# Per-head value-bias columns staged by the Pool engine into a two-slot buffer for the attention-output evacuation

A Trainium2 kernel in raw Bass, reviewed for correctness before it was run.

## The reference

~~~python
import numpy as np
import jax
import jax.numpy as jnp
def _softmax(x, axis=-1):
    return jax.nn.softmax(x, axis=axis)
def _gelu(x):
    return jax.nn.gelu(x, approximate=True)
def _silu(x):
    return jax.nn.silu(x)
def _sigmoid(x):
    return jax.nn.sigmoid(x)
def _layernorm(x, axis=-1, eps=1e-05):
    m = jnp.mean(x, axis=axis, keepdims=True)
    v = jnp.var(x, axis=axis, keepdims=True)
    return (x - m) / jnp.sqrt(v + eps)
def _scatter_add(tgt, idx, src, axis=0):
    return tgt.at[idx].add(src)
def _segment_sum(src, seg, n):
    return jax.ops.segment_sum(src, seg, n)
kernel_name = 'mk_flamingo_gated_d1_seqx_r8_f0e491'
def setup_inputs(seed: int=0):
    np.random.seed(seed)
    _w = jnp.asarray
    def _rec_inputs():
        import jax
        import jax.numpy as jnp
        _rk = jax.random.key(seed)
        x = 7.22e-05 + 1 * jax.random.normal(jax.random.fold_in(_rk, 1), (4, 256, 256), jnp.float32)
        _lenS = 256 - jax.random.randint(jax.random.fold_in(_rk, 7), (4,), 0, max(1, 256 // 4) + 1, jnp.int32)
        _lenS2 = 256 - jax.random.randint(jax.random.fold_in(_rk, 8), (4,), 0, max(1, 256 // 4) + 1, jnp.int32)
        _ctx_512P = jax.random.normal(jax.random.fold_in(_rk, 11), (4, 16, 64), jnp.float32)
        _ctx_512c = jax.random.dirichlet(jax.random.fold_in(_rk, 511), 0.3 * jnp.ones((16,), jnp.float32), (4, 256))
        _ctx_512t = jnp.einsum('bsk,bkd->bsd', _ctx_512c, _ctx_512P)
        _ctx_512t = _ctx_512t * jax.lax.rsqrt(jnp.mean(jnp.square(_ctx_512t)) + 1e-12) * 0.953939
        ctx_512 = -0.000514642 + 1.00011 * (_ctx_512t + 0.3 * jax.random.normal(jax.random.fold_in(_rk, 611), (4, 256, 64), jnp.float32))
        _g = jax.random.normal(jax.random.fold_in(_rk, 9001), (2, 1), jnp.float32)
        _g = jnp.sign(_g) * jnp.maximum(jnp.abs(_g), 1.0) + (_g == 0) * 1.0
        g_xattn = _g[0]
        g_ffn = _g[1]
        return (x, ctx_512, g_xattn, g_ffn)
    x, ctx_512, g_xattn, g_ffn = _rec_inputs()
    def _L0_xattn_setup():
        import jax, jax.numpy as jnp
        import numpy as np
        N_HEADS = 16
        N_KV_HEADS = 4
        ROPE_THETA = 10000.0
        EPS = 1e-05
        def _rms_norm(x, w):
            var = jnp.mean(x * x, axis=-1, keepdims=True)
            return x * jax.lax.rsqrt(var + EPS) * w
        def _rope_sin_cos(T, head_dim, dtype):
            inv_freq = 1.0 / ROPE_THETA ** (jnp.arange(0, head_dim, 2, dtype=jnp.float32) / head_dim)
            t = jnp.arange(T, dtype=jnp.float32)
            freqs = jnp.outer(t, inv_freq)
            emb = jnp.concatenate([freqs, freqs], -1)
            return (jnp.sin(emb).astype(dtype)[None, None], jnp.cos(emb).astype(dtype)[None, None])
        def _rotate_half(x):
            h = x.shape[-1] // 2
            x1, x2 = (x[..., :h], x[..., h:])
            return jnp.concatenate([-x2, x1], axis=-1)
        key = jax.random.key(seed)
        ks = jax.random.split(key, 6)
        B, T, C = (2, 256, 256)
        Ckv = C // N_HEADS * N_KV_HEADS
        return {'q': jax.random.normal(ks[0], (B, T, C), jnp.float32), 'k': jax.random.normal(ks[1], (B, T, Ckv), jnp.float32), 'v': jax.random.normal(ks[2], (B, T, Ckv), jnp.float32), 'q_norm_w': jnp.ones((C,), jnp.float32), 'k_norm_w': jnp.ones((Ckv,), jnp.float32), 'w_out': jax.random.normal(ks[3], (C, C), jnp.float32) * C ** (-0.5)}
    _L0_xattn_all = _L0_xattn_setup()
    _L0_xattn_in = {k: v for k, v in _L0_xattn_all.items() if k in ('q_norm_w', 'k_norm_w', 'w_out')}
    del _L0_xattn_all
    def _L0_ffn_setup():
        import jax, jax.numpy as jnp
        import numpy as np
        import math
        B, S, D = (2, 256, 256)
        H, HD = (16, 128)
        E, I = (4, 256)
        TOP_K = 2
        ROPE_THETA = 10000.0
        def _layernorm(x, w, b):
            mu = jnp.mean(x, axis=-1, keepdims=True)
            var = jnp.mean(jnp.square(x - mu), axis=-1, keepdims=True)
            return (x - mu) * jax.lax.rsqrt(var + 1e-05) * w + b
        def _rotate_half(x):
            x1, x2 = jnp.split(x, 2, axis=-1)
            return jnp.concatenate((-x2, x1), axis=-1)
        def _attention(h, wq, bq, wk, bk, wv, bv, wo, bo):
            b, s, _ = h.shape
            q = (h @ wq + bq).reshape(b, s, H, HD).transpose(0, 2, 1, 3)
            k = (h @ wk + bk).reshape(b, s, H, HD).transpose(0, 2, 1, 3)
            v = (h @ wv + bv).reshape(b, s, H, HD).transpose(0, 2, 1, 3)
            inv_freq = 1.0 / ROPE_THETA ** (jnp.arange(0, HD, 2, dtype=jnp.float32) / HD)
            freqs = jnp.arange(s, dtype=jnp.float32)[:, None] * inv_freq[None, :]
            emb = jnp.concatenate((freqs, freqs), axis=-1)
            cos = jnp.cos(emb)[None, None]
            sin = jnp.sin(emb)[None, None]
            q = q * cos + _rotate_half(q) * sin
            k = k * cos + _rotate_half(k) * sin
            scores = jnp.einsum('bhqd,bhkd->bhqk', q, k) / math.sqrt(HD)
            causal = jnp.tril(jnp.ones((s, s), bool))
            scores = jnp.where(causal[None, None], scores, jnp.finfo(jnp.float32).min)
            probs = jax.nn.softmax(scores.astype(jnp.float32), axis=-1).astype(q.dtype)
            out = jnp.einsum('bhqk,bhkd->bhqd', probs, v)
            out = out.transpose(0, 2, 1, 3).reshape(b, s, H * HD)
            return out @ wo + bo
        def _moe(h, w_gate, we1, be1, we2, be2):
            b, s, d = h.shape
            x = h.reshape(-1, d)
            t = x.shape[0]
            raw = jax.nn.softmax(x @ w_gate, axis=-1)
            top_vals, top_idx = jax.lax.top_k(raw, TOP_K)
            w = jax.nn.softmax(top_vals, axis=-1)
            comb = jnp.zeros((t, E), x.dtype).at[jnp.arange(t)[:, None], top_idx].add(w)
            hmid = jax.nn.gelu(jnp.einsum('td,edi->tei', x, we1) + be1[None], approximate=False)
            eout = jnp.einsum('tei,eid->ted', hmid, we2) + be2[None]
            out = jnp.einsum('te,ted->td', comb, eout)
            return out.reshape(b, s, d)
        key = jax.random.key(seed)
        ks = jax.random.split(key, 20)
        s = 0.02
        p = {'hidden_states': jax.random.normal(ks[0], (B, S, D), jnp.float32), 'wq': jax.random.normal(ks[1], (D, H * HD), jnp.float32) * s, 'bq': jnp.zeros((H * HD,), jnp.float32), 'wk': jax.random.normal(ks[2], (D, H * HD), jnp.float32) * s, 'bk': jnp.zeros((H * HD,), jnp.float32), 'wv': jax.random.normal(ks[3], (D, H * HD), jnp.float32) * s, 'bv': jnp.zeros((H * HD,), jnp.float32), 'wo': jax.random.normal(ks[4], (H * HD, D), jnp.float32) * s, 'bo': jnp.zeros((D,), jnp.float32), 'ln1_w': jnp.ones((D,), jnp.float32), 'ln1_b': jnp.zeros((D,), jnp.float32), 'ln2_w': jnp.ones((D,), jnp.float32), 'ln2_b': jnp.zeros((D,), jnp.float32), 'w_gate': jax.random.normal(ks[5], (D, E), jnp.float32) * s, 'we1': jax.random.normal(ks[6], (E, D, I), jnp.float32) * s, 'be1': jnp.zeros((E, I), jnp.float32), 'we2': jax.random.normal(ks[7], (E, I, D), jnp.float32) * s, 'be2': jnp.zeros((E, D), jnp.float32)}
        return p
    _L0_ffn_all = _L0_ffn_setup()
    _L0_ffn_in = {k: v for k, v in _L0_ffn_all.items() if k in ('wq', 'bq', 'wk', 'bk', 'wv', 'bv', 'wo', 'bo', 'ln1_w', 'ln1_b', 'ln2_w', 'ln2_b', 'w_gate', 'we1', 'be1', 'we2', 'be2')}
    del _L0_ffn_all
    return {'x': x, 'ctx_512': ctx_512, 'g_xattn': g_xattn, 'g_ffn': g_ffn, 'L0_xattn_q_norm_w': _L0_xattn_in['q_norm_w'], 'L0_xattn_k_norm_w': _L0_xattn_in['k_norm_w'], 'L0_xattn_w_out': _L0_xattn_in['w_out'], 'L0_ffn_wq': _L0_ffn_in['wq'], 'L0_ffn_bq': _L0_ffn_in['bq'], 'L0_ffn_wk': _L0_ffn_in['wk'], 'L0_ffn_bk': _L0_ffn_in['bk'], 'L0_ffn_wv': _L0_ffn_in['wv'], 'L0_ffn_bv': _L0_ffn_in['bv'], 'L0_ffn_wo': _L0_ffn_in['wo'], 'L0_ffn_bo': _L0_ffn_in['bo'], 'L0_ffn_ln1_w': _L0_ffn_in['ln1_w'], 'L0_ffn_ln1_b': _L0_ffn_in['ln1_b'], 'L0_ffn_ln2_w': _L0_ffn_in['ln2_w'], 'L0_ffn_ln2_b': _L0_ffn_in['ln2_b'], 'L0_ffn_w_gate': _L0_ffn_in['w_gate'], 'L0_ffn_we1': _L0_ffn_in['we1'], 'L0_ffn_be1': _L0_ffn_in['be1'], 'L0_ffn_we2': _L0_ffn_in['we2'], 'L0_ffn_be2': _L0_ffn_in['be2']}
def reference(x, ctx_512, g_xattn, g_ffn, L0_xattn_q_norm_w, L0_xattn_k_norm_w, L0_xattn_w_out, L0_ffn_wq, L0_ffn_bq, L0_ffn_wk, L0_ffn_bk, L0_ffn_wv, L0_ffn_bv, L0_ffn_wo, L0_ffn_bo, L0_ffn_ln1_w, L0_ffn_ln1_b, L0_ffn_ln2_w, L0_ffn_ln2_b, L0_ffn_w_gate, L0_ffn_we1, L0_ffn_be1, L0_ffn_we2, L0_ffn_be2):
    import jax
    import jax.numpy as jnp
    def _L0_xattn_ref(q, k, v, q_norm_w, k_norm_w, w_out):
        import jax, jax.numpy as jnp
        import numpy as np
        N_HEADS = 16
        N_KV_HEADS = 4
        ROPE_THETA = 10000.0
        EPS = 1e-05
        def _rms_norm(x, w):
            var = jnp.mean(x * x, axis=-1, keepdims=True)
            return x * jax.lax.rsqrt(var + EPS) * w
        def _rope_sin_cos(T, head_dim, dtype):
            inv_freq = 1.0 / ROPE_THETA ** (jnp.arange(0, head_dim, 2, dtype=jnp.float32) / head_dim)
            t = jnp.arange(T, dtype=jnp.float32)
            freqs = jnp.outer(t, inv_freq)
            emb = jnp.concatenate([freqs, freqs], -1)
            return (jnp.sin(emb).astype(dtype)[None, None], jnp.cos(emb).astype(dtype)[None, None])
        def _rotate_half(x):
            h = x.shape[-1] // 2
            x1, x2 = (x[..., :h], x[..., h:])
            return jnp.concatenate([-x2, x1], axis=-1)
        B, T, C = q.shape
        hd = C // N_HEADS
        g = N_HEADS // N_KV_HEADS
        q = _rms_norm(q, q_norm_w)
        k = _rms_norm(k, k_norm_w)
        q = q.reshape(B, T, N_HEADS, hd).transpose(0, 2, 1, 3)
        k = k.reshape(B, T, N_KV_HEADS, hd).transpose(0, 2, 1, 3)
        v = v.reshape(B, T, N_KV_HEADS, hd).transpose(0, 2, 1, 3)
        sin, cos = _rope_sin_cos(T, hd, q.dtype)
        q = q * cos + _rotate_half(q) * sin
        k = k * cos + _rotate_half(k) * sin
        qg = q.reshape(B, N_KV_HEADS, g, T, hd)
        scale = 1.0 / jnp.sqrt(jnp.asarray(hd, q.dtype))
        scores = jnp.einsum('bgnqd,bgkd->bgnqk', qg, k) * scale
        causal = jnp.tril(jnp.ones((T, T), bool))
        scores = jnp.where(causal, scores, jnp.asarray(-1e+30, scores.dtype))
        attn = jax.nn.softmax(scores, axis=-1)
        out = jnp.einsum('bgnqk,bgkd->bgnqd', attn, v)
        out = out.reshape(B, N_HEADS, T, hd).transpose(0, 2, 1, 3).reshape(B, T, C)
        return out @ w_out.T
    def _L0_ffn_ref(hidden_states, wq, bq, wk, bk, wv, bv, wo, bo, ln1_w, ln1_b, ln2_w, ln2_b, w_gate, we1, be1, we2, be2):
        import jax, jax.numpy as jnp
        import numpy as np
        import math
        B, S, D = (2, 256, 256)
        H, HD = (16, 128)
        E, I = (4, 256)
        TOP_K = 2
        ROPE_THETA = 10000.0
        def _layernorm(x, w, b):
            mu = jnp.mean(x, axis=-1, keepdims=True)
            var = jnp.mean(jnp.square(x - mu), axis=-1, keepdims=True)
            return (x - mu) * jax.lax.rsqrt(var + 1e-05) * w + b
        def _rotate_half(x):
            x1, x2 = jnp.split(x, 2, axis=-1)
            return jnp.concatenate((-x2, x1), axis=-1)
        def _attention(h, wq, bq, wk, bk, wv, bv, wo, bo):
            b, s, _ = h.shape
            q = (h @ wq + bq).reshape(b, s, H, HD).transpose(0, 2, 1, 3)
            k = (h @ wk + bk).reshape(b, s, H, HD).transpose(0, 2, 1, 3)
            v = (h @ wv + bv).reshape(b, s, H, HD).transpose(0, 2, 1, 3)
            inv_freq = 1.0 / ROPE_THETA ** (jnp.arange(0, HD, 2, dtype=jnp.float32) / HD)
            freqs = jnp.arange(s, dtype=jnp.float32)[:, None] * inv_freq[None, :]
            emb = jnp.concatenate((freqs, freqs), axis=-1)
            cos = jnp.cos(emb)[None, None]
            sin = jnp.sin(emb)[None, None]
            q = q * cos + _rotate_half(q) * sin
            k = k * cos + _rotate_half(k) * sin
            scores = jnp.einsum('bhqd,bhkd->bhqk', q, k) / math.sqrt(HD)
            causal = jnp.tril(jnp.ones((s, s), bool))
            scores = jnp.where(causal[None, None], scores, jnp.finfo(jnp.float32).min)
            probs = jax.nn.softmax(scores.astype(jnp.float32), axis=-1).astype(q.dtype)
            out = jnp.einsum('bhqk,bhkd->bhqd', probs, v)
            out = out.transpose(0, 2, 1, 3).reshape(b, s, H * HD)
            return out @ wo + bo
        def _moe(h, w_gate, we1, be1, we2, be2):
            b, s, d = h.shape
            x = h.reshape(-1, d)
            t = x.shape[0]
            raw = jax.nn.softmax(x @ w_gate, axis=-1)
            top_vals, top_idx = jax.lax.top_k(raw, TOP_K)
            w = jax.nn.softmax(top_vals, axis=-1)
            comb = jnp.zeros((t, E), x.dtype).at[jnp.arange(t)[:, None], top_idx].add(w)
            hmid = jax.nn.gelu(jnp.einsum('td,edi->tei', x, we1) + be1[None], approximate=False)
            eout = jnp.einsum('tei,eid->ted', hmid, we2) + be2[None]
            out = jnp.einsum('te,ted->td', comb, eout)
            return out.reshape(b, s, d)
        a = _attention(_layernorm(hidden_states, ln1_w, ln1_b), wq, bq, wk, bk, wv, bv, wo, bo)
        h = hidden_states + a
        m = _moe(_layernorm(h, ln2_w, ln2_b), w_gate, we1, be1, we2, be2)
        return h + m
    x = x + jnp.tanh(g_xattn[0]) * _L0_xattn_ref(_layernorm(x, axis=-1), ctx_512, ctx_512, L0_xattn_q_norm_w, L0_xattn_k_norm_w, L0_xattn_w_out)
    x = x + jnp.tanh(g_ffn[0]) * _L0_ffn_ref(_layernorm(x, axis=-1), L0_ffn_wq, L0_ffn_bq, L0_ffn_wk, L0_ffn_bk, L0_ffn_wv, L0_ffn_bv, L0_ffn_wo, L0_ffn_bo, L0_ffn_ln1_w, L0_ffn_ln1_b, L0_ffn_ln2_w, L0_ffn_ln2_b, L0_ffn_w_gate, L0_ffn_we1, L0_ffn_be1, L0_ffn_we2, L0_ffn_be2)
    return x
_drawn_inputs = setup_inputs
def setup_inputs(seed=0):
    import zlib
    import numpy as np
    out = dict(_drawn_inputs(seed))
    spreads = {'L0_xattn_q_norm_w': (1.0, 0.2),
     'L0_xattn_k_norm_w': (1.0, 0.2),
     'L0_ffn_bq': (0.0, 0.469),
     'L0_ffn_bk': (0.0, 0.602),
     'L0_ffn_bv': (0.0, 0.1),
     'L0_ffn_bo': (0.0, 0.1),
     'L0_ffn_ln1_w': (1.0, 0.2),
     'L0_ffn_ln1_b': (0.0, 0.1),
     'L0_ffn_ln2_w': (1.0, 0.2),
     'L0_ffn_ln2_b': (0.0, 0.1),
     'L0_ffn_be1': (0.0, 0.1),
     'L0_ffn_be2': (0.0, 0.1)}
    factors = {}
    for name, (base, spread) in spreads.items():
        noise = np.random.default_rng([zlib.crc32(name.encode()), seed]).standard_normal(out[name].shape)
        drawn = base * np.exp(spread * noise) if base else spread * noise
        out[name] = jnp.asarray(drawn.astype(out[name].dtype))
    for name, factor in factors.items():
        out[name] = (out[name] * factor).astype(out[name].dtype)
    return out
~~~

## The kernel before

This version passed the check below.

Parts that the change does not touch are left out, as marked.

~~~python
from contextlib import ExitStack
import numpy as np
import concourse.bass as bass
from concourse import mybir
F32 = mybir.dt.float32
F32R = mybir.dt.float32r
BF16 = mybir.dt.bfloat16
I32 = mybir.dt.int32
ALU = mybir.AluOpType
ACT = mybir.ActivationFunctionType
AX = mybir.AxisListType
P = 128
B, S, D = 4, 256, 256
NT = B * S // P
KT = D // P
XH, XG, XD = 16, 4, 16
XS = 8
XP = 12
VP, VZ = 128, 96
H, HD = 16, 128
NP = H // 2
U = 2 * B
NU = NP * U
LEAD = 6
E, I, IT = 4, 256, 2
NE = E * IT
WE_CUT = (KT * E * I + NE * D) // NP
BIG = 1e30
EPS = 1e-5
RSQRT_SEED = 1597463007.0
C_ID, C_MASK, C_XCOS, C_XSIN, C_RCOSQ, C_RSINQ, C_RCOSK, C_RSINK, C_TIE = 0, 128, 384, 416, 448, 704, 960, 1216, 1472
C_END = 1488
B_BQ, B_BK, B_L1W, B_L1B, B_L2W, B_L2B, B_BE1, B_END = 0, 16, 32, 34, 36, 38, 40, 48
R_QW, R_KW, R_BO, R_GX, R_GF, R_END = 0, 256, 320, 576, 577, 578
W_Q, W_K, W_V = 0, 1, 2
def build_kernel(nc, x, ctx_in, cst, cols, rows, bv, wqkv, wo, w_out_t, w_gate, be2, we, out):
    with ExitStack() as stack:
        def sb(name, shape, dt=F32):
            return stack.enter_context(nc.sbuf_tensor(name, shape, dt))
        def ps(name, shape=(P, 512), dt=F32):
            return stack.enter_context(nc.psum_tensor(name, list(shape), dt))
        def sem(name):
            return stack.enter_context(nc.semaphore(name))
        x_sb = sb("x_sb", [P, NT, D])
        ctx_sb = sb("ctx_sb", [P, NT, 64])
        cst_sb = sb("cst_sb", [P, C_END])
        bf_sb = sb("bf_sb", [P, 256], BF16)
        cols_sb = sb("cols_sb", [P, B_END])
        rows_sb = sb("rows_sb", [P, R_END])
        q_room = sb("q_room", [P, H * HD])
        bv_cols = sb("bv_cols", [P, H])
        w_out_sb = sb("w_out_sb", [P, KT, D])
        w_gate_sb = sb("w_gate_sb", [P, KT, E])
        be2_sb = sb("be2_sb", [E, D])
        yacc = sb("yacc", [P, NT, D])
        hH = sb("hH", [P, KT, NT * P], F32R)
        hL = sb("hL", [P, KT, NT * P], F32R)
        mv = sb("mv", [P, NT, 2])
        bnst = sb("bnst", [P, NT, 6])
        small = sb("small", [P, 160])
        stg = sb("stg", [P, 3, KT, 256])
        stgo = sb("stgo", [P, 2, D])
        qk_parts = sb("qk_parts", [P, 2, 4 * KT * HD], F32R)
        wqkH = qk_parts[:, 0, :].rearrange("p (c k n) -> p c k n", c=4, k=KT)
        wqkL = qk_parts[:, 1, :].rearrange("p (c k n) -> p c k n", c=4, k=KT)
        wvH = sb("wvH", [P, KT, 256], F32R)
        wvL = sb("wvL", [P, KT, 256], F32R)
        woH = sb("woH", [P, 2, D], F32R)
        woL = sb("woL", [P, 2, D], F32R)
        qk_bias = sb("qk_bias", [P, 4])
# ... lines 71 to 74 left out
        QT = room[:, 0:4 * NT * P].rearrange("p (c n) -> p c n", c=4)
        V = sb("V", [P, NT, 256])
# ... lines 77 to 79 left out
        PR = sb("PR", [P, 2, 512])
        PTs = sb("PTs", [P, 2, 512])
        o_parts = sb("o_parts", [P, 2, 1024], F32R)
        oH = o_parts[:, 0, :].rearrange("p (m r n) -> p m r n", m=2, r=2)
        oL = o_parts[:, 1, :].rearrange("p (m r n) -> p m r n", m=2, r=2)
        weH = sb("weH", [P, 4096], F32R)
        weL = sb("weL", [P, 4096], F32R)
# ... lines 87 to 91 left out
        G = sb("G", [P, 2, 512])
        GH = o_parts[:, :, :].rearrange("p m (k n) -> p m k n", k=IT)
        GL = qk_parts[:, :, :].rearrange("p m (k n) -> p m k n", k=IT)
# ... lines 95 to 103 left out
        WC = sb("WC", [P, 2, 2, P])
        WS = sb("WS", [P, 2, 2, P])
# ... lines 106 to 110 left out
        WKC = sb("WKC", [P, 2, 64])
        WKS = sb("WKS", [P, 2, 64])
        kf = yacc[:, 0:2, :].rearrange("p t n -> p (t n)").rearrange("p (t n) -> p t n", t=NT)
        kf2 = yacc[:, 2:4, :].rearrange("p t n -> p (t n)").rearrange("p (t n) -> p t n", t=NT)
        kr = yacc[:, 4:6, :].rearrange("p t n -> p (t n)").rearrange("p (t n) -> p t n", t=NT)
        nh = sb("nh", [P, 2, D])
        hT = sm[:, :, :].rearrange("p a n -> p (a n)")[:, 0:512].rearrange("p (k n) -> p k n", k=KT)
        bank = [ps(f"bank{n}") for n in range(8)]
        S_B = bank[0:2]
        PT_B = bank[2:4]
        O_B = bank[4:6]
        ident = cst_sb[:, C_ID:C_ID + P]
        ident_bf = bf_sb[:, 0:P]
        mask_bf = bf_sb[:, P:2 * P]
        names = """d_x0 d_x1 d_x2 d_x3 d_ctx d_cst d_rope d_cols d_rows d_bv d_wout d_small d_wqkv d_wo d_we d_sw0 d_sw1 d_out
        bf_ready dve_seq pool_seq ssk_done wtab_ready va_ready qn_ready q_parts qpack_ready kpack_ready
        m6_pe m7_pe m6_free m7_free s_pe s_max s_exp pt_pe pt_copy_act pt_copy_dve pv_pe oT_ready o_pe o_done tanh_done
        nh_ready yacc_init hT_ready hH_ready h_ready we_half we_ready
        wqk_ready wqk_half wqk_bias wv_ready wv_half wo_ready wo_half b_recip c_gmax c_gexp c_gdiff chunk_pe chunk_sin chunk_cos rope_done
        b_s b_max b_exp b_norm b_pt b_ptcopy b_pv b_oH b_oL b_wo b_yadd v_pe v_ready
        c_nh c_tr c_hT c_hH c_h c_logit c_comb c_combT_pe c_combT c_be c_init c_mid c_gelu c_gH c_gL c_exp_pe c_acc c_fin"""
        s = {n: sem(n) for n in names.split()}
        def wait(eng, name, value):
            eng.wait_ge(s[name], value)
        x_v = x.rearrange("b (t p) d -> p (b t) d", p=P)
        ctx_v = ctx_in.rearrange("b (t p) d -> p (b t) d", p=P)
        out_v = out.rearrange("b (t p) d -> p (b t) d", p=P)
        def piece(k):
            g, j = divmod(k, 3)
            return (g, 0, [4 * g + n for n in range(4)]) if j == 0 else (g, 1, [4 * g + 2 * (j - 1) + n for n in range(2)])
        M6, M7 = [("Q", 0, 0, 0), ("Q", 0, 0, 1)], [("K", b) for b in range(B)]
        for b in range(B):
            M6 += [("Q", b, 1, 0), ("Q", b, 1, 1)] + ([("OT", b - 1)] if b else [])
            M6 += [("Q", b + 1, 0, 0), ("Q", b + 1, 0, 1)] if b + 1 < B else []
            M7 += [("PJ", b), ("NT", b)]
        M6 += [("OT", B - 1)]
        m6 = {e: n for n, e in enumerate(M6)}
        m7 = {e: n for n, e in enumerate(M7)}
        NPX = XP * B
        def copied_by_act(p):
            return p % 3 != 0
        def copier(p):
            by_act = [copied_by_act(n) for n in range(p + 1)]
            return ("pt_copy_act", sum(by_act)) if by_act[p] else ("pt_copy_dve", p + 1 - sum(by_act))
        def steps(eng, step, peeled=1):
            for j in range(U):
                step(0, j)
            with eng.Fori(1, NP - peeled) as i:
                for j in range(U):
                    step(i, j)
            for i in range(NP - peeled, NP):
                for j in range(U):
                    step(i, j)
            for j in range(4):
                step(NP, j)
        def unit(i, j, lag):
            if not isinstance(i, int):
                return True
            return 0 <= U * i + j - lag < NU
        def chunk_at(j):
            return (j + LEAD) % 4, (j + LEAD) // 4 % 2
        def v_event(i, j):
            return j % 2 == 1 and (not isinstance(i, int) or (i < NP and 2 < B * i + (j + 3) // 2 < B * NP))
        def pt_copy(eng, p):
            eng.wait_ge(s["pt_pe"], p + 1)
            if p >= 2:
                eng.wait_ge(s["pv_pe"], p - 1)
            copy = eng.tensor_copy if eng is nc.vector else eng.copy
            copy(PTs[:, p % 2, :], PT_B[p % 2][:, :]).then_inc(s[copier(p)[0]], 1)
        h2T = qk_room[:, :, :].rearrange("p a n -> p (a n)").rearrange("p (k n) -> p k n", k=KT)
        second_nh = (nh, on)
        def output_bank(m):
            return bank[5 if isinstance(m, int) and m == NU // 2 - 1 else 7]
        def out_bank(m, hf):
            return bank[(6, 2)[m % 2] + hf]
        bank_bf = [bank[n][:, :].bitcast(BF16) for n in (6, 7)]
        block = stack.enter_context(nc.Block())
        @block.sync
        def _(sp):
            for b in range(B):
                sp.dma_start(x_sb[:, 2 * b:2 * b + 2, :], x_v[:, 2 * b:2 * b + 2, :]).then_inc(s[f"d_x{b}"], 16)
                if b == 0:
                    sp.dma_start(cst_sb[:, 0:C_RCOSQ], cst[:, 0:C_RCOSQ]).then_inc(s["d_cst"], 16)
            sp.dma_start(cols_sb[:, :], cols).then_inc(s["d_cols"], 16)
            sp.dma_start(cst_sb[:, C_RCOSQ:C_END], cst[:, C_RCOSQ:C_END]).then_inc(s["d_rope"], 16)
            sp.dma_start(stg[:, :, :, :], wqkv[0]).then_inc(s["d_wqkv"], 16)
            sp.dma_start(stgo[:, :, :], wo[0]).then_inc(s["d_wo"], 16)
            sp.dma_start(w_out_sb[:, :, :], w_out_t).then_inc(s["d_wout"], 16)
            sp.dma_start(stge[:, :], we[0]).then_inc(s["d_we"], 16)
            sp.dma_start(w_gate_sb[:, :, :], w_gate).then_inc(s["d_small"], 16)
            sp.dma_start(be2_sb[:, :], be2).then_inc(s["d_small"], 16)
            sp.dma_start(bv_cols[:, :], bv.rearrange("o (h d) -> d (o h)", d=HD), allow_slow_non_contiguous=True).then_inc(s["d_bv"], 16)
            sp.wait_ge(s["wv_ready"], 1)
            sp.wait_ge(s["wqk_ready"], 4)
            sp.dma_start(stg[:, :, :, :], wqkv[1]).then_inc(s["d_wqkv"], 16)
            sp.wait_ge(s["wo_ready"], 1)
            sp.dma_start(stgo[:, :, :], wo[1]).then_inc(s["d_wo"], 16)
            def swap(n, q):
                sp.wait_ge(s["chunk_sin"], n + 1)
                sp.dma_start(qk_sw[0:64, q, :], qk_t[64:128, q, :]).then_inc(s[f"d_sw{q}"], 16)
                sp.dma_start(qk_sw[64:128, q, :], qk_t[0:64, q, :]).then_inc(s[f"d_sw{q}"], 16)
# ... lines 212 to 222 left out
        def _(pool):
# ... lines 224 to 232 left out
            for t in range(2):
                def table(col, heads):
                    return cst_sb[:, col + t * XD:col + (t + 1) * XD].unsqueeze(1).to_broadcast([P, heads, XD])
                w = rows_sb[:, R_KW:R_KW + 64].rearrange("p (h d) -> p h d", d=XD)
                c, sn = table(C_XCOS, 4), table(C_XSIN, 4)
# ... lines 238 to 275 left out
            def low_qk(c, p):
                r, k = divmod(c, 2)
                col = B_BQ + 16 * k + 2 * p + r
                pool.tensor_copy(qk_bias[:, c:c + 1], cols_sb[:, bass.ds(col, 1)]).then_inc(s["wqk_bias"], 1)
                pool.wait_ge(s["wqk_half"], 4 * p + c + 1)
                pool.tensor_tensor(wqkL[:, c], stg[:, k, :, r * HD:(r + 1) * HD], wqkH[:, c].bitcast(F32),
                                   ALU.subtract).then_inc(s["wqk_ready"], 1)
            def low_v(p):
                pool.wait_ge(s["wv_half"], p + 1)
                pool.tensor_tensor(wvL[:, :, :], stg[:, W_V, :, :], wvH[:, :, :].bitcast(F32), ALU.subtract).then_inc(s["wv_ready"], 1)
            def low_o(p):
                pool.wait_ge(s["wo_half"], p + 1)
                pool.tensor_tensor(woL[:, :, :], stgo[:, :, :], woH[:, :, :].bitcast(F32), ALU.subtract).then_inc(s["wo_ready"], 1)
            prep(0, 0)
            prep(0, 1)
# ... lines 291 to 303 left out
            for c in range(4):
                r, k = divmod(c, 2)
                pool.tensor_copy(wqkH[:, c], stg[:, k, :, r * HD:(r + 1) * HD]).then_inc(s["wqk_half"], 1)
                low_qk(c, 0)
            pool.tensor_copy(wvH[:, :, :], stg[:, W_V, :, :]).then_inc(s["wv_half"], 1)
            low_v(0)
            pool.wait_ge(s["d_wo"], 16)
            pool.tensor_copy(woH[:, :, :], stgo[:, :, :]).then_inc(s["wo_half"], 1)
            low_o(0)
            def hidden_low(b):
                pool.wait_ge(s["hH_ready"], b + 1)
                cut = slice(256 * b, 256 * (b + 1))
                pool.tensor_tensor(hL[:, :, cut], hT[:, :, :], hH[:, :, cut].bitcast(F32), ALU.subtract).then_inc(s["h_ready"], 1)
                pool.wait_ge(s["nh_ready"], b + 1)
                y = yacc[:, 2 * b:2 * b + 2, :]
                pool.tensor_tensor(y, y, rows_sb[:, R_BO:R_BO + D].unsqueeze(1).to_broadcast([P, 2, D]), ALU.add).then_inc(s["yacc_init"], 1)
            def rope_add(n, sw_count, q, c, g):
                pool.wait_ge(s["chunk_cos"], n + 1)
                pool.wait_ge(s[f"d_sw{q}"], sw_count)
                v = QT[:, c, 512 * g:512 * (g + 1)]
                pool.tensor_tensor(v, v, qk_sw[:, q, :], ALU.subtract).then_inc(s["rope_done"], 1)
            for b in range(B - 1):
                hidden_low(b)
            for n in range(LEAD):
                rope_add(n, 32 * (n // 2 + 1), n % 2, n % 4, n // 4)
                if n == 1:
                    hidden_low(B - 1)
            def step(i, j):
                more = not (isinstance(i, int) and i >= NP - 1)
                if more and j < 4:
                    low_qk(j, i + 1)
                if j == 3 and not (isinstance(i, int) and (i == 0 or i >= NP - 1)):
                    low_o(i)
                if more and j == 4:
                    low_v(i + 1)
                if j == 7 and not (isinstance(i, int) and i >= NP):
                    pool.wait_ge(s["we_half"], i + 1)
                    cut = bass.ds(WE_CUT * i, WE_CUT)
                    pool.tensor_tensor(weL[:, cut], stge[:, :], weH[:, cut].bitcast(F32), ALU.subtract).then_inc(s["we_ready"], 1)
                if j == 3 and isinstance(i, int) and i == NP - 1:
                    low_o(i)
                if unit(i, j, -LEAD):
                    c, g = chunk_at(j)
                    rope_add(U * i + j + LEAD, 32 * (4 * i + (j + LEAD) // 2 + 1), j % 2, c, g)
            steps(pool, step)
            def hidden_low2(b):
                pool.wait_ge(s["c_hH"], b + 1)
                cut = slice(256 * b, 256 * (b + 1))
# ... lines 352 to 363 left out
        def _(act):
# ... lines 365 to 389 left out
            for p in range(NPX):
# ... lines 391 to 398 left out
                for n, h in enumerate(heads):
                    ins = act.activation(PR[:, p % 2, n * width:(n + 1) * width], S_B[p % 2][:, n * width:(n + 1) * width],
                                         ACT.Exp, bias=nxm[:, p % 2, n:n + 1])
                ins.then_inc(s["s_exp"], 1)
                if k in (2, 3):
                    q_evac(b, 1, k - 2)
                if k == 5 and b:
                    o_evac(b - 1)
                if k in (7, 9) and b + 1 < B:
                    q_evac(b + 1, 0, (k - 7) // 2)
                if k == 4 and b >= 2:
                    h_high(b - 2)
                if p >= 5 and p % 3 == 2:
                    oT_evac((p - 5) // 3)
            for p in range(NPX - 2, NPX):
                if copied_by_act(p):
                    pt_copy(act, p)
            oT_evac(NPX // 3 - 1)
            h_high(B - 2)
            o_evac(B - 1)
            def v_out(m, b):
                act.wait_ge(s["v_pe"], m + 1)
                act.activation(V[:, 2 * b:2 * b + 2, :].rearrange("p t n -> p (t n)"), bank[6][:, :], ACT.Copy).then_inc(s["v_ready"], 1)
            def o_bias(i, j):
                if isinstance(i, int):
                    n = 2 * ((U * i + j - 2) // U) + j % 2
                    return bv_cols[:, n:n + 1]
                return bv_cols[:, bass.ds(2 * i + (j % 2 if j >= 2 else j - 2), 1)]
            v_out(0, 0)
            v_out(1, 1)
            h_high(B - 1)
            v_out(2, 2)
            def step(i, j):
                T = U * i + j
                q = j % 2
                more = not (isinstance(i, int) and i >= NP - 1)
                if unit(i, j, 0):
                    act.wait_ge(s["b_max"], T + 1)
                    if unit(i, j, 2):
                        act.wait_ge(s["b_pt"], T - 1)
                    for t in range(2):
                        a, e = ((0, P), (P, 3 * P))[t]
                        ins = act.activation(PR[:, q, a:e], sm[:, q, a:e], ACT.Exp, bias=nm[:, q, t:t + 1], scale=-1.0,
                                             accum_out=rs[:, q, t:t + 1])
                        ins.then_inc(s["b_exp"], 1)
                if unit(i, j, 1):
                    act.wait_ge(s["b_pt"], T)
                    if unit(i, j, 3):
                        act.wait_ge(s["b_pv"], T - 2)
                    act.activation(PTs[:, 1 - q, 0:384], bank[2][:, 0:384], ACT.Copy).then_inc(s["b_ptcopy"], 1)
                if unit(i, j, 2):
                    act.wait_ge(s["d_bv"], 16)
                    act.wait_ge(s["b_pv"], T - 1)
                    if unit(i, j, 6):
                        act.wait_ge(s["b_wo"], 4 * i + (j - 2) // 2 - 1)
                    act.activation(oH[:, ((j - 2) // 2) % 2, q, :], bank[3][:, 0:256], ACT.Identity, bias=o_bias(i, j)).then_inc(s["b_oH"], 1)
                m = (j + 2) // 2
                if j % 2 == 0 and (not isinstance(i, int) or (2 < B * i + m < B * NP)):
                    v_out(B * i + m, m % B)
                if more and j < 4:
                    if j == 0:
                        act.wait_ge(s["d_wqkv"], 16 * (i + 2))
                    act.wait_ge(s["chunk_pe"], U * i + j + 5)
                    r, k = divmod(j, 2)
                    act.activation(wqkH[:, j], stg[:, k, :, r * HD:(r + 1) * HD], ACT.Copy).then_inc(s["wqk_half"], 1)
                if j == 3 and not (isinstance(i, int) and (i == 0 or i >= NP)):
                    act.wait_ge(s["d_wo"], 16 * (i + 1))
                    act.wait_ge(s["b_wo"], 4 * i)
                    act.activation(woH[:, :, :], stgo[:, :, :], ACT.Copy).then_inc(s["wo_half"], 1)
                if more and j == 4:
                    act.wait_ge(s["v_pe"], 4 * i + 4)
                    act.activation(wvH[:, :, :], stg[:, W_V, :, :], ACT.Copy).then_inc(s["wv_half"], 1)
                if j == 0 and not (isinstance(i, int) and (i == 0 or i >= NP)):
                    act.wait_ge(s["we_ready"], i)
                    act.dma_start(stge[:, :], we[bass.ds(i, 1)].rearrange("a p n -> (a p) n")).then_inc(s["d_we"], 16)
                if j == 5 and not (isinstance(i, int) and (i == 0 or i >= NP - 1)):
                    act.wait_ge(s["wo_ready"], i + 1)
                    act.dma_start(stgo[:, :, :], wo[bass.ds(i + 1, 1)].rearrange("a p w n -> (a p) w n")).then_inc(s["d_wo"], 16)
                if j == 6 and not (isinstance(i, int) and i >= NP):
                    act.wait_ge(s["d_we"], 16 * (i + 1))
                    act.activation(weH[:, bass.ds(WE_CUT * i, WE_CUT)], stge[:, :], ACT.Copy).then_inc(s["we_half"], 1)
                if j == 6 and not (isinstance(i, int) and i >= NP - 2):
                    act.wait_ge(s["wqk_ready"], 4 * (i + 2))
                    act.wait_ge(s["wv_ready"], i + 2)
                    act.dma_start(stg[:, :, :, :], wqkv[bass.ds(i + 2, 1)].rearrange("a p w k n -> (a p) w k n")).then_inc(s["d_wqkv"], 16)
            steps(act, step, 2)
            def hidden_high2(b):
# ... lines 486 to 490 left out
            for n in range(2 * NE):
                if n in (2, 4):
                    hidden_high2(1 + n // 2)
                if n == 4:
                    act.wait_ge(s["c_gmax"], 1)
                    act.activation(gate[:, 64:96], gate[:, 32:64], ACT.Exp).then_inc(s["c_gexp"], 1)
                    act.wait_ge(s["c_gdiff"], 1)
                    act.activation(gate[:, 400:408], gate[:, 392:400], ACT.Exp).then_inc(s["c_gexp"], 1)
                c, m = divmod(n, NE)
                act.wait_ge(s["c_mid"], n + 1)
                if n >= 2:
                    act.wait_ge(s["c_gL"], n - 1)
                act.activation(G[:, n % 2, :], bank[n % 2][:, :], ACT.Gelu,
                               bias=cols_sb[:, B_BE1 + m:B_BE1 + m + 1]).then_inc(s["c_gelu"], 1)
                act.wait_ge(s["c_gelu"], n + 1)
                if n >= 4:
# ... lines 507 to 509 left out
        def _(dve):
# ... lines 511 to 518 left out
            def rsqrt_step(h, y, t, n):
                if n <= 2:
                    for c in range(n):
                        ins = dve.tensor_scalar(t[:, c:c + 1], y[:, c:c + 1], y[:, c:c + 1], h[:, c:c + 1], ALU.mult, ALU.mult)
                    link(ins)
                else:
                    link(dve.tensor_tensor(t, y, y, ALU.mult))
                    link(dve.tensor_tensor(t, t, h, ALU.mult))
# ... lines 527 to 530 left out
            SM = lambda a, n: small[:, a:a + n]
            q_scale = lambda n: 32 + n if n < 2 else 54 + n
            def stats(first, last):
                for t in range(first, last):
# ... lines 535 to 609 left out
            def residual(b, phase):
# ... lines 611 to 632 left out
                if phase == 5:
# ... lines 634 to 641 left out
                    ins.then_inc(s["nh_ready"], 1)
            def affine(b, dst, bank_n, w, bias):
                for k in range(KT):
                    ins = dve.tensor_scalar(dst[:, k, :], bank[bank_n][:, 256 * k:256 * (k + 1)], cols_sb[:, w + k:w + k + 1],
                                            cols_sb[:, bias + k:bias + k + 1], ALU.mult, ALU.add)
                return ins
            def hidden_t(b):
                dve.wait_ge(s["m7_pe"], m7["NT", b] + 1)
                if b == 0:
                    dve.wait_ge(s["d_cols"], 16)
                else:
                    dve.wait_ge(s["h_ready"], b)
                ins = affine(b, hT, 7, B_L1W, B_L1B)
# ... lines 655 to 657 left out
            for p in range(NPX):
# ... lines 659 to 663 left out
                dve.tensor_reduce(nxm[:, p % 2, 0:len(heads)], S_B[p % 2][:, :].rearrange("p (h n) -> p h n", h=len(heads)),
                                  AX.X, ALU.max, negate=True).then_inc(s["s_max"], 1)
                if p >= 2 and not copied_by_act(p - 2):
                    pt_copy(dve, p - 2)
                if p == 0:
# ... lines 669 to 683 left out
            for p in range(NPX - 2, NPX):
                if not copied_by_act(p):
                    pt_copy(dve, p)
            norm_out(NPX // 3 - 2)
            hidden_t(B - 2)
            norm_out(NPX // 3 - 1)
            def rope_part(out, q, c, col):
                return dve.scalar_tensor_tensor(out.rearrange("p (b t) -> p b t", b=2), O_B[q][:, :].rearrange("p (b t) -> p b t", b=2),
                                                qk_bias[:, c:c + 1], cst_sb[:, col:col + 256].unsqueeze(1).to_broadcast([P, 2, 256]),
                                                ALU.add, ALU.mult)
            def rope_sin(n, q, c, guard):
                dve.wait_ge(s["chunk_pe"], n + 1)
                if guard:
                    dve.wait_ge(s["rope_done"], n - 1)
                rope_part(qk_t[:, q, :], q, c, C_RSINK if c % 2 else C_RSINQ).then_inc(s["chunk_sin"], 1)
            def rope_cos(q, c, cols_):
                rope_part(QT[:, c, cols_], q, c, C_RCOSK if c % 2 else C_RCOSQ).then_inc(s["chunk_cos"], 1)
            groups = (slice(0, 512), slice(512, 1024))
            def rope(n):
                rope_sin(n, n % 2, n % 4, n >= 2)
                rope_cos(n % 2, n % 4, groups[n // 4])
            dve.wait_ge(s["d_rope"], 16)
            dve.wait_ge(s["wqk_bias"], 4)
            residual(B - 1, 0)
            residual(B - 1, 1)
# ... lines 709 to 727 left out
                    link(dve.tensor_scalar(v, mv[:, 2 * b:2 * b + n, 1], EPS, None, ALU.add))
                    rsqrt_seed(v, y, h)
                if 2 <= phase <= 4:
                    rsqrt_step(h, y, w, n)
                if phase == 5:
                    for t in range(n):
                        if b + t // 2 >= 2 and t % 2 == 0:
                            dve.wait_ge(s["c_tr"], b + t // 2 - 1)
                        ins = dve.tensor_scalar(second_nh[(b + t // 2) % 2][:, t % 2, :], yacc[:, 2 * b + t, :], mv[:, 2 * b + t, 0:1],
                                                y[:, t:t + 1], ALU.subtract, ALU.mult)
                        if t % 2:
                            ins.then_inc(s["c_nh"], 1)
            def second_t(b):
                dve.wait_ge(s["c_tr"], b + 1)
                affine(b, h2T[:, :, 256 * b:256 * (b + 1)], 4, B_L2W, B_L2B).then_inc(s["c_hT"], 1)
            def o_low(i, j):
                dve.wait_ge(s["b_oH"], U * i + j - 1)
                h = oH[:, ((j - 2) // 2) % 2, j % 2, :]
                if isinstance(i, int):
                    n = 2 * ((U * i + j - 2) // U) + j % 2
                    bias = bv_cols[:, n:n + 1]
                else:
                    bias = bv_cols[:, bass.ds(2 * i + (j % 2 if j >= 2 else j - 2), 1)]
                dve.scalar_tensor_tensor(oL[:, ((j - 2) // 2) % 2, j % 2, :], bank[3][:, 0:256], bias, h.bitcast(F32),
                                         ALU.add, ALU.subtract).then_inc(s["b_oL"], 1)
            def maxima(i, j):
                T, q = U * i + j, j % 2
                dve.wait_ge(s["b_s"], T + 1)
                if unit(i, j, 2):
                    dve.wait_ge(s["b_exp"], 2 * (T - 1))
                dve.memset(small[:, 111:112], 0.0)
                dve.tensor_tensor_reduce(sm[:, q, 0:P], S_B[q][:, 0:P], cst_sb[:, C_MASK + P:C_MASK + 256], 1.0, 3e38,
                                         ALU.add, ALU.min, nm[:, q, 0:1])
                dve.tensor_tensor_reduce(sm[:, q, P:3 * P], S_B[q][:, P:3 * P], cst_sb[:, C_MASK:C_MASK + 256], 1.0, 3e38,
                                         ALU.add, ALU.min, nm[:, q, 1:2]).then_inc(s["b_max"], 1)
            dve.wait_ge(s["h_ready"], B)
            maxima(0, 0)
            for n in range(4, LEAD):
                rope(n)
            dve.wait_ge(s["yacc_init"], B)
            while_exp = {61: [(0, 0)], 62: [(0, 1), (0, 2)], 63: [(0, 3)]}
            extra = {63: [(0, 4), (0, 5)],
                     64: [(1, 0), (1, 1)], 65: [(0, -1), (1, 2), (1, 3), (1, 4), (1, 5)], 66: [(1, -1)]}
            def step(i, j):
                T = U * i + j
                q = j % 2
                if unit(i, j, 0) and not (isinstance(i, int) and T == 0):
                    maxima(i, j)
                c, g = chunk_at(j)
                if unit(i, j, -LEAD):
                    if 2 <= j < 6:
                        dve.wait_ge(s["wqk_bias"], 4 * (i + 1) + j - 2 + 1)
                    rope_sin(T + LEAD, q, c, True)
                last = isinstance(i, int) and i == NP
                if unit(i, j, 2) and last:
                    o_low(i, j)
                if last:
                    for b, phase in extra.get(T, []):
                        second_t(b) if phase < 0 else second_norm(b, phase)
                if j % 2 == 1 and unit(i, j, 5):
                    m = (j - 5) // 2
# ... lines 789 to 791 left out
                    dve.tensor_tensor(y, y, output_bank(B * i + m)[:, :], ALU.add).then_inc(s["b_yadd"], 1)
                if isinstance(i, int):
                    for b, phase in while_exp.get(T, []):
                        second_norm(b, phase)
                if unit(i, j, 0):
                    dve.wait_ge(s["b_exp"], 2 * (T + 1))
                    dve.reciprocal(rs[:, q, :], rs[:, q, :]).then_inc(s["b_recip"], 1)
                    dve.wait_ge(s["b_recip"], T + 1)
                    dve.tensor_scalar(PR[:, q, 0:P], PR[:, q, 0:P], rs[:, q, 0:1], None, ALU.mult)
                    dve.tensor_scalar(PR[:, q, P:3 * P], PR[:, q, P:3 * P], rs[:, q, 1:2], None, ALU.mult).then_inc(s["b_norm"], 1)
                if unit(i, j, -LEAD):
                    rope_cos(q, c, groups[g])
                if unit(i, j, 2) and not last:
                    o_low(i, j)
                for b, phase in extra.get(T, []) if isinstance(i, int) and not last else []:
                    second_t(b) if phase < 0 else second_norm(b, phase)
            steps(dve, step)
            for phase in range(6):
# ... lines 810 to 816 left out
            link(dve.tensor_reduce(Gt(96, 8), V3(0), AX.X, ALU.max))
            dve.tensor_tensor(V3(32), V3(0), Gt(96, 8).unsqueeze(2).to_broadcast([P, NT, E]), ALU.subtract).then_inc(s["c_gmax"], 1)
            dve.wait_ge(s["c_gexp"], 1)
            link(dve.tensor_reduce(Gt(104, 8), V3(64), AX.X, ALU.add))
            link(dve.reciprocal(Gt(112, 8), Gt(104, 8)))
# ... lines 822 to 840 left out
            link(dve.tensor_reduce(Gt(384, 8), V3(216), AX.X, ALU.add))
            dve.tensor_tensor(Gt(392, 8), Gt(384, 8), Gt(376, 8), ALU.subtract).then_inc(s["c_gdiff"], 1)
            dve.wait_ge(s["c_gexp"], 2)
            link(dve.tensor_scalar(Gt(248, 8), Gt(400, 8), 1.0, None, ALU.add))
            link(dve.reciprocal(Gt(256, 8), Gt(248, 8)))
# ... lines 846 to 875 left out
        def _(pe):
# ... lines 877 to 990 left out
            def three(outp, pairs):
                n = 3 * len(pairs)
                m = 0
                for (aH, aL), (bH, bL) in pairs:
                    for l, r in ((aH, bL), (aL, bH), (aH, bH)):
                        ins = pe.matmul(outp, l, r, start=(m == 0), stop=(m == n - 1))
                        m += 1
                return ins
            def project_qk(n, q, c, g, guard):
                if guard:
                    pe.wait_ge(s["chunk_cos"], n - 1)
                cut = slice(512 * g, 512 * (g + 1))
                three(O_B[q][:, :], [((wqkH[:, c, k, :], wqkL[:, c, k, :]), (hH[:, k, cut], hL[:, k, cut])) for k in range(KT)]).then_inc(s["chunk_pe"], 1)
            def project_v(m, b, guard):
                if guard:
# ... lines 1006 to 1010 left out
            pe.wait_ge(s["h_ready"], 2)
            pe.wait_ge(s["wqk_ready"], 4)
            pe.wait_ge(s["oT_ready"], NPX // 3)
            project_qk(0, 0, 0, 0, False)
# ... lines 1015 to 1017 left out
            out_project(B - 1)
            pe.wait_ge(s["wv_ready"], 1)
            pe.wait_ge(s["m6_free"], len(M6))
            project_v(0, 0, False)
# ... lines 1022 to 1025 left out
            def scores(i, j):
                T = U * i + j
                b, r = j // 2, j % 2
                pe.wait_ge(s["rope_done"], U * i + 4 * (j // 4) + 2 * r + 2)
                if unit(i, j, 2):
                    pe.wait_ge(s["b_max"], T - 1)
# ... lines 1032 to 1041 left out
            def step(i, j):
                T = U * i + j
                q = j % 2
                early = isinstance(i, int) and (T == 0 or T > NU - LEAD)
                if unit(i, j, 0) and not early:
                    scores(i, j)
                if isinstance(i, int) and NU - LEAD <= T < NU - 1:
                    scores(*divmod(T + 1, U))
                if unit(i, j, -LEAD):
                    if 2 <= j < 6:
                        pe.wait_ge(s["wqk_ready"], 4 * (i + 1) + j - 2 + 1)
                    c, g = chunk_at(j)
                    project_qk(T + LEAD, q, c, g, True)
# ... lines 1055 to 1070 left out
                if v_event(i, j):
                    m = (j + 3) // 2
                    pe.wait_ge(s["wv_ready"], i + m // B + 1)
                    project_v(B * i + m, m % B, True)
                if j % 2 == 0 and unit(i, j, 4):
                    mo = (j - 4) // 2
                    pe.wait_ge(s["b_oL"], 8 * i + 2 * mo + 2)
                    pe.wait_ge(s["wo_ready"], i + mo // 4 + 1)
                    if not (isinstance(i, int) and (i == 0 and mo == 0 or B * i + mo == NU // 2 - 1)):
                        pe.wait_ge(s["b_yadd"], 4 * i + mo)
                    for t in range(2):
                        ins = three(output_bank(B * i + mo)[:, 256 * t:256 * (t + 1)],
                                    [((oH[:, mo % 2, r, t * P:(t + 1) * P], oL[:, mo % 2, r, t * P:(t + 1) * P]), (woH[:, r, :], woL[:, r, :])) for r in range(2)])
                    ins.then_inc(s["b_wo"], 1)
            def second_turn(b):
# ... lines 1086 to 1108 left out
            def expert_out(m):
# ... lines 1110 to 1113 left out
                for hf in range(2):
# ... lines 1115 to 1120 left out
                    ins.then_inc(s["c_exp_pe"], 1)
            pe.wait_ge(s["we_ready"], NP)
            for b in range(2):
                pe.wait_ge(s["c_h"], b + 1)
# ... lines 1125 to 1182 left out
def kernel(**inputs):
# ... lines 1184 to 1212 left out
    for name, v in arrays.items():
        args.append(nc.dram_tensor(name, v.shape, mybir.dt.from_np(v.dtype), kind="ExternalInput").ap())
    args.append(nc.dram_tensor("out_y", (B, S, D), F32, kind="ExternalOutput").ap())
# ... lines 1216 to 1219 left out
~~~

## The change

The attention-output evacuation on ScalarE and VectorE indexed `bv_cols` with a loop-dependent column on every unit. The change has Pool copy the two bias columns of the current head pair into a small `bv_pair` buffer, so both engines read a fixed address through `head_bias(j)`. Slot 0 serves units with `j >= 2`. Slot 1 holds the same pair for the two lagged units that fall in the next trip, and `bv_ready` announces each copy.

~~~diff
--- before.py
+++ after.py
@@ -48,8 +48,9 @@
         cols_sb = sb("cols_sb", [P, B_END])
         rows_sb = sb("rows_sb", [P, R_END])
         q_room = sb("q_room", [P, H * HD])
         bv_cols = sb("bv_cols", [P, H])
+        bv_pair = sb("bv_pair", [P, 2, 2])
         w_out_sb = sb("w_out_sb", [P, KT, D])
         w_gate_sb = sb("w_gate_sb", [P, KT, E])
         be2_sb = sb("be2_sb", [E, D])
         yacc = sb("yacc", [P, NT, D])
@@ -125,9 +126,9 @@
         names = """d_x0 d_x1 d_x2 d_x3 d_ctx d_cst d_rope d_cols d_rows d_bv d_wout d_small d_wqkv d_wo d_we d_sw0 d_sw1 d_out
         bf_ready dve_seq pool_seq ssk_done wtab_ready va_ready qn_ready q_parts qpack_ready kpack_ready
         m6_pe m7_pe m6_free m7_free s_pe s_max s_exp pt_pe pt_copy_act pt_copy_dve pv_pe oT_ready o_pe o_done tanh_done
         nh_ready yacc_init hT_ready hH_ready h_ready we_half we_ready
-        wqk_ready wqk_half wqk_bias wv_ready wv_half wo_ready wo_half b_recip c_gmax c_gexp c_gdiff chunk_pe chunk_sin chunk_cos rope_done
+        wqk_ready wqk_half wqk_bias wv_ready wv_half wo_ready wo_half b_recip c_gmax c_gexp c_gdiff chunk_pe chunk_sin chunk_cos rope_done bv_ready
         b_s b_max b_exp b_norm b_pt b_ptcopy b_pv b_oH b_oL b_wo b_yadd v_pe v_ready
         c_nh c_tr c_hT c_hH c_h c_logit c_comb c_combT_pe c_combT c_be c_init c_mid c_gelu c_gH c_gL c_exp_pe c_acc c_fin"""
         s = {n: sem(n) for n in names.split()}
         def wait(eng, name, value):
@@ -176,8 +177,10 @@
             if p >= 2:
                 eng.wait_ge(s["pv_pe"], p - 1)
             copy = eng.tensor_copy if eng is nc.vector else eng.copy
             copy(PTs[:, p % 2, :], PT_B[p % 2][:, :]).then_inc(s[copier(p)[0]], 1)
+        def head_bias(j):
+            return bv_pair[:, 0 if j >= 2 else 1, j % 2:j % 2 + 1]
         h2T = qk_room[:, :, :].rearrange("p a n -> p (a n)").rearrange("p (k n) -> p k n", k=KT)
         second_nh = (nh, on)
         def output_bank(m):
             return bank[5 if isinstance(m, int) and m == NU // 2 - 1 else 7]
@@ -323,14 +326,22 @@
                 v = QT[:, c, 512 * g:512 * (g + 1)]
                 pool.tensor_tensor(v, v, qk_sw[:, q, :], ALU.subtract).then_inc(s["rope_done"], 1)
             for b in range(B - 1):
                 hidden_low(b)
+            def head_biases(i, slot):
+                pool.tensor_copy(bv_pair[:, slot, :], bv_cols[:, bass.ds(2 * i, 2)]).then_inc(s["bv_ready"], 1)
+            pool.wait_ge(s["d_bv"], 16)
+            head_biases(0, 0)
             for n in range(LEAD):
                 rope_add(n, 32 * (n // 2 + 1), n % 2, n % 4, n // 4)
                 if n == 1:
                     hidden_low(B - 1)
             def step(i, j):
                 more = not (isinstance(i, int) and i >= NP - 1)
+                if j == 1 and not (isinstance(i, int) and (i == 0 or i >= NP)):
+                    head_biases(i, 0)
+                if j == 3 and not (isinstance(i, int) and i >= NP):
+                    head_biases(i, 1)
                 if more and j < 4:
                     low_qk(j, i + 1)
                 if j == 3 and not (isinstance(i, int) and (i == 0 or i >= NP - 1)):
                     low_o(i)
@@ -418,13 +429,8 @@
             o_evac(B - 1)
             def v_out(m, b):
                 act.wait_ge(s["v_pe"], m + 1)
                 act.activation(V[:, 2 * b:2 * b + 2, :].rearrange("p t n -> p (t n)"), bank[6][:, :], ACT.Copy).then_inc(s["v_ready"], 1)
-            def o_bias(i, j):
-                if isinstance(i, int):
-                    n = 2 * ((U * i + j - 2) // U) + j % 2
-                    return bv_cols[:, n:n + 1]
-                return bv_cols[:, bass.ds(2 * i + (j % 2 if j >= 2 else j - 2), 1)]
             v_out(0, 0)
             v_out(1, 1)
             h_high(B - 1)
             v_out(2, 2)
@@ -446,13 +452,14 @@
                     if unit(i, j, 3):
                         act.wait_ge(s["b_pv"], T - 2)
                     act.activation(PTs[:, 1 - q, 0:384], bank[2][:, 0:384], ACT.Copy).then_inc(s["b_ptcopy"], 1)
                 if unit(i, j, 2):
-                    act.wait_ge(s["d_bv"], 16)
+                    if j % 8 in (0, 2):
+                        act.wait_ge(s["bv_ready"], 2 * i + (1 if j == 2 else 0))
                     act.wait_ge(s["b_pv"], T - 1)
                     if unit(i, j, 6):
                         act.wait_ge(s["b_wo"], 4 * i + (j - 2) // 2 - 1)
-                    act.activation(oH[:, ((j - 2) // 2) % 2, q, :], bank[3][:, 0:256], ACT.Identity, bias=o_bias(i, j)).then_inc(s["b_oH"], 1)
+                    act.activation(oH[:, ((j - 2) // 2) % 2, q, :], bank[3][:, 0:256], ACT.Identity, bias=head_bias(j)).then_inc(s["b_oH"], 1)
                 m = (j + 2) // 2
                 if j % 2 == 0 and (not isinstance(i, int) or (2 < B * i + m < B * NP)):
                     v_out(B * i + m, m % B)
                 if more and j < 4:
@@ -742,14 +749,9 @@
                 affine(b, h2T[:, :, 256 * b:256 * (b + 1)], 4, B_L2W, B_L2B).then_inc(s["c_hT"], 1)
             def o_low(i, j):
                 dve.wait_ge(s["b_oH"], U * i + j - 1)
                 h = oH[:, ((j - 2) // 2) % 2, j % 2, :]
-                if isinstance(i, int):
-                    n = 2 * ((U * i + j - 2) // U) + j % 2
-                    bias = bv_cols[:, n:n + 1]
-                else:
-                    bias = bv_cols[:, bass.ds(2 * i + (j % 2 if j >= 2 else j - 2), 1)]
-                dve.scalar_tensor_tensor(oL[:, ((j - 2) // 2) % 2, j % 2, :], bank[3][:, 0:256], bias, h.bitcast(F32),
+                dve.scalar_tensor_tensor(oL[:, ((j - 2) // 2) % 2, j % 2, :], bank[3][:, 0:256], head_bias(j), h.bitcast(F32),
                                          ALU.add, ALU.subtract).then_inc(s["b_oL"], 1)
             def maxima(i, j):
                 T, q = U * i + j, j % 2
                 dve.wait_ge(s["b_s"], T + 1)
~~~

## The check

The check is the build for the chip, then a run in the instruction-level simulator with its race detector on. The run must end, and the outputs must be finite and agree with the reference within bounds. The ways it can end:

A. it passes
B. a data race: two accesses to the same memory (SBUF, PSUM or DRAM) that nothing orders, a PSUM bank conflict among them
C. a semaphore race: a wait that different increments can meet, or an increment or clear that is not ordered with a wait and can change what the wait sees
D. deadlock or hang: instructions wait on each other for ever, whether the build finds the cycle, the simulator stops, or the run times out
E. NaN or inf turns up in an output or on the way
F. wrong values: finite, but they differ from the reference by more than the check allows
G. a read of memory that was never written or still holds another tile's data, or an access out of bounds
H. the build refuses the kernel: no space, an operand or instruction that the hardware rules do not allow, or a check of the builder such as low-precision accumulation
I. the chip stops the program with an error

## The review, before the run

**Values and layout.** The evacuation runs two units behind. In trip `i`, `j >= 2` belongs to pair `i` and `j < 2` to pair `i-1`. `head_bias` picks slot 0 or slot 1 accordingly, and column `j % 2` is the head. Slot 1 is written with pair `i` at (i,3) and used at (i+1,0) and (i+1,1). Shapes are [P,2] to [P,2]. For unit (7,1) the old code gave column 13, and pair 6, column 1 agrees.

**Counts of `bv_ready`.** Pool is the only incrementer: 1 in the prologue, 2 at (0,3), then 2i+1 at (i,1) and 2i+2 at (i,3). ACT waits for 2i at j=0 and 2i+1 at j=2. At i=8, j=0 the wait is 16, which is the total; (8,2) is excluded by `unit`. These match.

**Write before read.** ACT waits directly. DVE's `o_low` waits `b_oH`, which ACT increments after its `bv_ready` wait, so DVE is covered transitively. Pool waits `d_bv` before its first read of `bv_cols`.

**Deadlock.** ACT (i,2) needs Pool (i,1), which needs DVE's `rope_cos` of (i,0), which needs ACT's exponentials of (i,0). Nothing in that chain needs a later ACT step.

**Reuse of slot 0.** Neither copy carries a wait of its own; each relies on the preceding `rope_add`. Before (i,1), Pool ran `rope_add` at (i,0), waiting `chunk_cos >= 8i+7`. DVE raises that in step (i,0), after `o_low(i-1,7)`, which itself followed ACT's read. For i=7, `unit(7,0,-6)` gives 62 < 64, so the wait still exists. Safe.

**Reuse of slot 1, trips 1 to 6.** Before (i,3), Pool ran `rope_add` at (i,2), waiting `chunk_cos >= 8i+9`. DVE raises that in step (i,2), after `o_low(i,1)`. Safe.

**Reuse of slot 1, trip 7.** This is the place that deserves the least trust.
- `unit(7,2,-LEAD)` computes 56+2+6 = 64, which is not below NU = 64. There is no `rope_add` at (7,2).
- `more` is false, so there is no `low_qk` either. Pool does nothing at j=2.
- Pool's last waits before `head_biases(7, 1)` are those of `rope_add(63, ...)` at (7,1): `chunk_cos >= 64` and `d_sw1`.
- DVE raises `chunk_cos` to 64 with `rope_cos` in step (7,1). Only afterwards does the same step run `o_low(7,1)`, which reads `bv_pair[:, 1, 1:2]`.
- ACT's evacuation at (7,1) reads the same column. It comes after that step's exponentials, the only part of ACT's step (7,1) that DVE waits for (`b_exp >= 116`) before `rope_cos`.
- The swap DMA behind `d_sw1` waits only `chunk_sin`, which is raised earlier still.

Pool's write of pair 7 into slot 1 is therefore unordered with both reads of pair 6. The Trainium skill's architecture overview says engines run in parallel and synchronise only through semaphores, so position in the step list gives no order across engines.

The `low_o(7)` at j=3 would have helped. Its `wo_half >= 8` follows ACT's `b_wo >= 28`, and that follows `b_oL >= 56`, the increment of `o_low(7,1)`. It is issued after `head_biases`, so it comes too late.

The swap DMA and the 512-column subtraction on Pool probably delay the write past both reads in time. The values may well come out right, but a detector that follows semaphore order should report the pair.

**Other points.** `bass.ds(2 * i, 2)` reads at most columns 14 and 15 of 16. The buffer is 16 bytes per partition. Dtypes are all F32, and the arithmetic is unchanged.

Chances: A 9%, B 83%, C 2%, D 2%, E 0.5%, F 1.5%, G 0.5%, H 1%, I 0.5%.

Forecast: B

## The result

The version failed with a data race.

~~~text
RaceCondition: Single-core race (core 0)
WRITE(bv_pair) without proper synchronization with prior op READ(bv_pair) which is DVE instruction #978, but this WRITE is only synchronized with DVE instructions through #977.
Prior Instruction I-2688 : DVE TensorScalarPtr wait:S[b_oH]>=56 out=[dt.float32r@o_parts_set+1792:[[2048, 128], [1, 256]]] in=[dt.float32@bank3_set:[[512, 128], [1, 256]], dt.float32@bv_pair_set+3:[[4, 128], [1, 1]], dt.float32@o_parts_set+768:[[2048, 128], [1, 256]]] op0=AluOpType.add reverse0=False op1=AluOpType.subtract reverse1=False apply_transpose=False is_tensor_scalar_addr=False is_scalar_tensor_tensor=True is_tensor_tensor_scan=False negate_second_output=False  update:S[b_oL]++1
Current Instruction I-611 :  PL TensorCopy out=[dt.float32@bv_pair_set+2:[[4, 128], [1, 2]]] in=[dt.float32@bv_cols_set+14:[[16, 128], [1, 2]]]  update:S[bv_ready]++1
~~~

## The repair

A later version passed the same check. Against the failing version:

~~~diff
--- before.py
+++ after.py
@@ -334,18 +334,20 @@
             for n in range(LEAD):
                 rope_add(n, 32 * (n // 2 + 1), n % 2, n % 4, n // 4)
                 if n == 1:
                     hidden_low(B - 1)
             def step(i, j):
                 more = not (isinstance(i, int) and i >= NP - 1)
                 if j == 1 and not (isinstance(i, int) and (i == 0 or i >= NP)):
                     head_biases(i, 0)
                 if j == 3 and not (isinstance(i, int) and i >= NP):
+                    if isinstance(i, int) and i == NP - 1:
+                        pool.wait_ge(s["b_oL"], U * i)
                     head_biases(i, 1)
                 if more and j < 4:
                     low_qk(j, i + 1)
                 if j == 3 and not (isinstance(i, int) and (i == 0 or i >= NP - 1)):
                     low_o(i)
                 if more and j == 4:
                     low_v(i + 1)
                 if j == 7 and not (isinstance(i, int) and i >= NP):
                     pool.wait_ge(s["we_half"], i + 1)
~~~

## Why

**The fault.** Pool's second copy of the last full trip overwrites slot 1 of `bv_pair` while the previous pair may still be read. The lines are `if j == 3 and not (isinstance(i, int) and i >= NP):` followed by `head_biases(i, 1)`. The copy itself has no wait. It depends on whatever Pool waited for earlier.

**Placing the two instructions.** `U = 2 * B` is 8 and `NP` is 8.
- The DVE reader waits `S[b_oH]>=56`. `o_low` waits `U * i + j - 1`, so 8i + j = 57, which is (7,1). `head_bias(1)` selects slot 1, column 1, matching `bv_pair_set+3`.
- The Pool writer reads `bv_cols_set+14`, which is `bass.ds(2 * i, 2)` with i = 7. It writes `bv_pair_set+2`, which is slot 1. It is `head_biases(7, 1)` at (7,3).

The reader wants column 1 of pair 6, and the writer puts pair 7 there.

**Why trips 1 to 6 are ordered.** At (i,2) Pool runs `rope_add`, which waits `chunk_cos` >= 8i+9. DVE raises that in its step (i,2), after `o_low(i,1)` in the step before. Pool's copy at (i,3) follows in program order. In trip 0 the slot has no earlier reader.

**Why trip 7 is not.** `unit(7, 2, -LEAD)` tests 56 + 2 + 6 = 64 against `NU` = 64 and is false. `more` is false as well, so Pool does nothing at (7,2). Its last wait on DVE before the copy is in `rope_add` at (7,1), n = 63, which waits `chunk_cos` >= 64.

DVE raises that value in step (7,1) at `rope_cos(q, c, groups[g])`. The next thing in that step is `o_low(i, j)`. So Pool is ordered behind the `rope_cos` but not behind the read after it. This agrees with the tool: the read is `#978`, and the write is synchronized only through `#977`.

`low_o(7)`, also at j = 3, would have brought the missing order. It waits `wo_half`, behind ACT's `b_wo` >= 28, behind PE's wait for `b_oL` >= 56. It stands after `head_biases`.

**The repair.** `pool.wait_ge(s["b_oL"], U * i)` before the copy waits for 56. The first `o_low` is at T = 2, so the one at T raises `b_oL` to T - 1. The one at T = 57 raises it to 56, which is exactly the reader.

The same wait covers ScalarE. `o_low(7,1)` waits `b_oH` >= 56, which ACT raises with its own read of that column.

The guard `i == NP - 1` limits the wait to the one trip that makes this copy without the `rope_add` at j = 2. Both added lines belong to the cure, and it is a real ordering rather than a silenced check. The later version passed.

**Not settled.** The message names only the DVE read. By the printed code, ACT's read at (7,1) is equally unordered against the failing write: before `rope_cos`, the printed part of DVE's step (7,1) waits for nothing of ACT's step (7,1) except its exponentials. No run shows that pair reported. Nor does any run show whether the failing version's values were right.

## On a chip

Possibly: the architecture overview of the Trainium skill says that engines run in parallel and are ordered only by semaphores, so Pool could put head 15's bias where unit 55 needs head 13's, giving finite wrong values and no error. By the code, Pool still runs a 512-column subtraction after `chunk_cos` reaches 64, so the read may well come first, but nothing guarantees it. No chip run is shown.

## The review in hindsight

The review was right in letter, place and mechanism. The deciding step was to treat the last trip apart from the loop: "`unit(7,2,-LEAD)` computes 56+2+6 = 64, which is not below NU = 64. There is no `rope_add` at (7,2)."

It had already asked what orders each slot when it is rewritten, and had found that the copies rely on a neighbouring `rope_add`. It then placed `rope_cos` before `o_low` inside DVE's step (7,1), which is the boundary between `#977` and `#978` in the message. It also closed the tempting way out by noting that `low_o(7)` is issued after `head_biases`.

Its further claim, that ACT's read is unordered too, follows from the printed code, but the tool's message neither confirms nor refutes it. No step of the review is contradicted by the run.

## What to carry to other kernels

When a staging buffer is rewritten without a wait of its own, name the earlier wait that orders the write behind the last read on each engine that reads it, and check that this wait exists in every trip, the peeled last one above all. A pipelined step that runs ahead stops early, and it takes with it any order that others borrowed from it. Compare positions inside the producer's step too: a semaphore raised one instruction before the read does not cover that read.
